# A change to a kernel

A Trainium2 kernel in raw Bass. Each change is traced through the code before it is run; then its result is given, and at the end why.

## The inputs

From the reference program:

~~~python
kernel_name = 'mk_pixart_seq_d2_seqx_r8_b7dfe6'
~~~

The reference program's inputs, by name, type and shape:

~~~text
x: float32 [16, 128, 128]
ctx_1024: float32 [16, 128, 128]
cond_1024: float32 [16, 128]
L0_xcond_Wq: float32 [128, 128]
L0_xcond_bq: float32 [128]
L0_xcond_Wkv: float32 [128, 256]
L0_xcond_bkv: float32 [256]
L0_xcond_Wp: float32 [128, 128]
L0_xcond_bp: float32 [128]
L0_xcond_Wss_q: float32 [128, 256]
L0_xcond_bss_q: float32 [256]
L0_xcond_Wss_kv: float32 [128, 256]
L0_xcond_bss_kv: float32 [256]
L1_xcond_W_mod: float32 [128, 768]
L1_xcond_b_mod: float32 [768]
L1_xcond_W_qkv: float32 [128, 384]
L1_xcond_b_qkv: float32 [384]
L1_xcond_W_proj: float32 [128, 128]
L1_xcond_b_proj: float32 [128]
L1_xcond_W_qc: float32 [128, 128]
L1_xcond_b_qc: float32 [128]
L1_xcond_W_kvc: float32 [128, 256]
L1_xcond_b_kvc: float32 [256]
L1_xcond_W_cproj: float32 [128, 128]
L1_xcond_b_cproj: float32 [128]
L1_xcond_W_mlp1: float32 [128, 512]
L1_xcond_b_mlp1: float32 [512]
L1_xcond_W_mlp2: float32 [512, 128]
L1_xcond_b_mlp2: float32 [128]
~~~

## The kernel

This version passes the check below. Parts that the changes do not touch are left out, as marked.

~~~python
from contextlib import ExitStack
import concourse.bass as bass
from concourse import mybir
F32 = mybir.dt.float32
BF16 = mybir.dt.bfloat16
U32 = mybir.dt.uint32
ALU = mybir.AluOpType
ACT = mybir.ActivationFunctionType
AX = mybir.AxisListType
CROSS0, SELF1, CROSS1 = range(3)
LAYERS = 3
EPS = (1e-5, 1e-6, 1e-6, 1e-6)
B, T, H = 16, 128, 128
HEADS = 16
D = H // HEADS
PAIRS = HEADS // 2
HALF = 64
MLP = 4
UNITS = LAYERS * B
PER = 4
GROUPS = UNITS // PER
MLP_GROUPS = B // PER
TOK = PER * T
CHUNK = HEADS // 2
CP = CHUNK // 2
Q_PART = (0, 0, 0, 1, 1, 2)
K_PART = (0, 1, 2, 0, 1, 0)
TERMS = len(Q_PART)
SROWS = TERMS * D
MROWS = SROWS + 2
STACKS = 3
MOVES = 2 * TERMS
MISC = 3
R_Q, R_K, R_V = (0, 3, 6), (1, 4, 7), (2, 5, 8)
R_SSQ, R_SSKV, R_MOD, R_MLP1, ROWS = 9, 11, 13, 19, 23
M_SCALE = (0, 5, None, 7)
M_SHIFT = (1, 4, None, 6)
M_KV_SCALE, M_KV_SHIFT = 2, 3
def build(nc, x, ctx_1024, cond_1024, L0_xcond_Wq, L0_xcond_bq, L0_xcond_Wkv, L0_xcond_bkv,
# ... lines 40 to 47 left out
    def row(v):
        return v.rearrange("(r n) -> r n", n=H)
    with ExitStack() as stack:
        def sb(name, shape, dt=F32):
            return stack.enter_context(nc.sbuf_tensor(name, shape, dt))
        def sem(name):
            return stack.enter_context(nc.semaphore(name))
        score_ps = stack.enter_context(nc.psum_tensor("score_ps", [128, 2, 512], F32))
        keyed_ps = stack.enter_context(nc.psum_tensor("keyed_ps", [128, 2, 512], F32))
        attn_ps = stack.enter_context(nc.psum_tensor("attn_ps", [128, 512], F32))
        misc_ps = stack.enter_context(nc.psum_tensor("misc_ps", [128, MISC, 512], F32))
        xs = sb("xs", [T, B, H])
# ... lines 60 to 64 left out
        w1, w2 = sb("w1", [H, MLP * H]), sb("w2", [H, MLP, H])
        w_qk = sb("w_qk", [H, LAYERS, 2, H])
        brow, brow_p = sb("brow", [ROWS, H]), sb("brow_p", [ROWS, H])
        bcol, bcol_p = sb("bcol", [H, ROWS]), sb("bcol_p", [H, ROWS])
        b_out = sb("b_out", [128, 4, H])
        b_gate = sb("b_gate", [128, 2, H])
        c_raw, c_exp, c_sig = sb("c_raw", [B, H]), sb("c_exp", [B, H]), sb("c_sig", [B, H])
        c_silu = sb("c_silu", [B, H])
        c_col, c_rep = sb("c_col", [H, B]), sb("c_rep", [H, B, 128])
        mod = sb("mod", [H, 8, B])
        gate = sb("gate", [128, B, 2, H])
        ident, ident_b = sb("ident", [128, 128]), sb("ident_b", [128, 128], BF16)
# ... lines 77 to 83 left out
        rest = sb("rest", [128, 2, TOK])
        stack_q = sb("stack_q", [128, STACKS, PAIRS, TOK], BF16)
        stack_k = sb("stack_k", [128, STACKS, PAIRS, TOK], BF16)
        values = sb("values", [T, STACKS, PER, HEADS, D + 1])
        neg_max = sb("neg_max", [T, 2, 2, PAIRS])
        max_parts = sb("max_parts", [T, 2, 2, 2, PAIRS], BF16)
        max_rows = sb("max_rows", [2 * HEADS, 2, T], BF16)
        probs = sb("probs", [T, 3, CHUNK * T])
        r_sum = sb("r_sum", [T, 2, HEADS])
        attn = sb("attn", [T, 2, H])
        attn_t = sb("attn_t", [H, 2, T])
        x_bias = sb("x_bias", [T, 2, H])
        branch = sb("branch", [T, 2, H])
        mlp_in = sb("mlp_in", [H, B, T])
        hidden = sb("hidden", [H, 2, MLP, 4 * T])
        mlp_out = sb("mlp_out", [T, 2, 4, H])
        loaded = {n: sem("loaded_" + n) for n in (
            "cond", "brow", "wss", "wmod", "wA", "wB", "wC", "w1", "w2", "bout")}
        x_in = [sem(f"x_in{i}") for i in range(4)]
        c_in = [sem(f"c_in{i}") for i in range(4)]
        consts_ready, stack_ones, values_ones = sem("consts_ready"), sem("stack_ones"), sem("values_ones")
# ... lines 105 to 110 left out
        qk_ps, hi_ready, rest_ready, split_ready = sem("qk_ps"), sem("hi_ready"), sem("rest_ready"), sem("split_ready")
# ... lines 112 to 115 left out
            sem("score_done"), sem("max_done"), sem("max_split"), sem("max_ps"), sem("max_row_ready"))
        max_landed = [sem(f"max_landed{i}") for i in range(4)]
        keyed_done, probs_ready, attn_done = sem("keyed_done"), sem("probs_ready"), sem("attn_done")
        sum_inv, attn_ready, attn_t_ps, attn_t_ready = (
            sem("sum_inv"), sem("attn_ready"), sem("attn_t_ps"), sem("attn_t_ready"))
        proj_ps, branch_added, x_bias_ready, gated = (
            sem("proj_ps"), sem("branch_added"), sem("x_bias_ready"), sem("gated"))
        hidden_ps, hidden_ready, mlp_ps, mlp_biased, mlp_gated = (
            sem("hidden_ps"), sem("hidden_ready"), sem("mlp_ps"), sem("mlp_biased"), sem("mlp_gated"))
        x_final, stored = sem("x_final"), sem("stored")
        block = stack.enter_context(nc.Block())
        FIRST, LAST = -10, UNITS + 5
        def unit(u):
            return 0 <= u < UNITS
        def front_at(tick, step):
            g, left = divmod(tick - step + 10, PER)
            return g if left == 0 and 0 <= g < GROUPS + MLP_GROUPS and (g < GROUPS or step < 2) else None
        def layer(g):
            return g // (B // PER)
        def batches(g):
            b = PER * (g % (B // PER))
            return b, b + PER
        NORMS = [(g, n) for g in range(GROUPS + MLP_GROUPS) for n in range(2)
                 if n == 0 or layer(g) in (CROSS0, CROSS1)]
        def norms_to(g, n):
            return NORMS.index((g, n)) + 1
        def stat_steps_to(g, n):
            return sum(1 if (layer(a), m) == (CROSS1, 1) else 2 * PER + 1 for a, m in NORMS[:norms_to(g, n)])
        def at_tick(tick):
            g1, g2, g3 = (front_at(tick, i) for i in (1, 2, 3))
            return ([("norm", g1, 0)] * (g1 is not None)
                    + [("norm", g2, 1)] * (g2 is not None and (g2, 1) in NORMS)
                    + [("k", g3)] * (g3 is not None) + [("gate", tick)] * (0 <= tick < B)
                    + [("q", g2)] * (g2 is not None) + [("v", g3)] * (g3 is not None)
                    + [("attn", tick - 1)] * unit(tick - 1) + [("max", tick + 2)] * unit(tick + 2)
                    + [("proj", tick - 1)] * unit(tick - 1))
        MISC_ORDER = [("bias",), ("mod",)] + [use for tick in range(FIRST, LAST) for use in at_tick(tick)]
        read_by = {"bias": lambda: (bias_cols, 3), "mod": lambda: (mod_ready, 2),
                   "norm": lambda g, n: (normed_t_ready, norms_to(g, n)),
                   "q": lambda g: (rest_ready, 2 * g + 1), "k": lambda g: (rest_ready, 2 * g + 2),
                   "v": lambda g: (v_ready, g + 1), "gate": lambda b: (gate_ready, b + 1),
                   "attn": lambda u: (attn_t_ready, u + 1), "max": lambda u: (max_row_ready, u + 1),
                   "proj": lambda u: (branch_added, u + 1)}
        def misc(*use):
            return misc_ps[:, MISC_ORDER.index(use) % MISC, :]
        def q_in_place(eng, g):
            eng.wait_ge(q_landed[g % STACKS], 16 * MOVES * (g // STACKS + 1))
        def k_in_place(eng, g):
            eng.wait_ge(k_landed[g % STACKS], 16 * MOVES * (g // STACKS + 1))
        def max_rows_landed(eng, u):
            eng.wait_ge(max_landed[u % 4], 32 * (u // 4 + 1))
        @block.sync
        def _(sp):
            for i in range(4):
                sp.dma_start(xs[:, 4 * i:4 * i + 4, :], x_d[:, 4 * i:4 * i + 4, :]).then_inc(x_in[i], 16)
                sp.dma_start(cs[:, 4 * i:4 * i + 4, :], ctx_d[:, 4 * i:4 * i + 4, :]).then_inc(c_in[i], 16)
                if i == 0:
                    sp.dma_start(wq0[:, :], L0_xcond_Wq).then_inc(loaded["wA"], 16)
                    sp.dma_start(wkv0[:, :], L0_xcond_Wkv).then_inc(loaded["wA"], 16)
                    sp.dma_start(wp0[:, :], L0_xcond_Wp).then_inc(loaded["wA"], 16)
            sp.dma_start(wqkv[:, :], L1_xcond_W_qkv).then_inc(loaded["wB"], 16)
            sp.dma_start(wproj[:, :], L1_xcond_W_proj).then_inc(loaded["wB"], 16)
            sp.dma_start(wqc[:, :], L1_xcond_W_qc).then_inc(loaded["wC"], 16)
            sp.dma_start(wkvc[:, :], L1_xcond_W_kvc).then_inc(loaded["wC"], 16)
            sp.dma_start(wcproj[:, :], L1_xcond_W_cproj).then_inc(loaded["wC"], 16)
            sp.dma_start(w1[:, :], L1_xcond_W_mlp1).then_inc(loaded["w1"], 16)
            sp.dma_start(w2[:, :, :], L1_xcond_W_mlp2.rearrange("(c p) n -> p c n", p=H)).then_inc(loaded["w2"], 16)
            def move_parts(g, n, parity):
                if parity == 0:
                    sp.wait_ge(hi_ready, 2 * g + n + 1)
                    sp.wait_ge(split_ready, 2 * (2 * g + n + 1))
                    if n == 1:
                        sp.wait_ge(stack_ones, min(g, STACKS - 1) + 1)
                    if g >= STACKS:
                        sp.wait_ge(keyed_done, 2 * PER * (g - STACKS + 1))
                at = HALF * parity
                dst, part, landed = ((stack_q, Q_PART, q_landed), (stack_k, K_PART, k_landed))[n]
                for t in range(TERMS):
                    sp.dma_start(dst[at + D * t:at + D * (t + 1), g % STACKS, :, :],
                                 parts[at:at + HALF, n, part[t], :]).then_inc(landed[g % STACKS], 16)
            def move_max(u):
                sp.wait_ge(max_row_ready, u + 1)
                if u >= PER * STACKS:
                    sp.wait_ge(keyed_done, 2 * (u - PER * STACKS) + 2)
                j = u % PER
                for e in range(2):
                    sp.dma_start(stack_q[HALF * e + SROWS:HALF * e + MROWS, u // PER % STACKS, :, T * j:T * (j + 1)],
                                 max_rows[2 * PAIRS * e:2 * PAIRS * (e + 1), u % 2, :]).then_inc(max_landed[u % 4], 16)
            for tick in range(FIRST, LAST):
                if unit(tick + 2):
                    move_max(tick + 2)
                for step in (3, 4, 5, 6):
                    if front_at(tick, step) is not None:
                        move_parts(front_at(tick, step), (step - 3) // 2, (step - 3) % 2)
            for q in range(4):
                sp.wait_ge(x_final, q + 1)
                sp.dma_start(out_d[:, 4 * q:4 * q + 4, :], xs[:, 4 * q:4 * q + 4, :]).then_inc(stored, 16)
            sp.wait_ge(stored, 16 * 4)
        @block.tensor
        def _(pe):
            misc_taken = [0]
            def take_misc(*use):
                n = misc_taken[0]
                assert MISC_ORDER[n] == use
                if n >= MISC:
                    kind, *which = MISC_ORDER[n - MISC]
                    pe.wait_ge(*read_by[kind](*which))
                misc_taken[0] += 1
                return misc(*use)
            def setup():
                pe.wait_ge(consts_ready, 4)
                pe.wait_ge(loaded["brow"], 16 * 9)
                pe.wait_ge(rows_permuted, 1)
                ps = take_misc("bias")
                pe.transpose(ps[:, 0:ROWS], brow[:, :], ident[0:ROWS, 0:ROWS])
                pe.transpose(ps[:, 32:32 + ROWS], brow_p[:, :], ident[0:ROWS, 0:ROWS])
                pe.wait_ge(cond_step, 3)
                pe.transpose(ps[:, 64:64 + B], c_silu[:, :], ident[0:B, 0:B]).then_inc(setup_ps, 1)
                pe.wait_ge(bias_cols, 3)
                pe.wait_ge(loaded["wss"], 32)
                pe.wait_ge(loaded["wmod"], 16)
                ps = take_misc("mod")
                blocks = [wssq[:, 0:H], wssq[:, H:2 * H], wsskv[:, 0:H], wsskv[:, H:2 * H]]
                blocks += [wmod[:, i * H:(i + 1) * H] for i in (0, 1, 3, 4)]
                for m, w in enumerate(blocks):
                    mm = pe.matmul(ps[:, B * m:B * (m + 1)], w, c_col[:, :], start=True, stop=True)
                mm.then_inc(setup_ps, 1)
            def gates(b):
                if b == 0:
                    pe.wait_ge(cond_rep, 1)
                ps = take_misc("gate", b)
                w = wmod[:, :].rearrange("k (a n) -> k a n", n=H)[:, 2:6:3, :]
                pe.matmul(ps[:, 0:2 * H], c_rep[:, b, :], w, start=True, stop=True).then_inc(gate_ps, 1)
            def transpose_normed(g, n):
                pe.wait_ge(normed_ready, norms_to(g, n))
                ps = take_misc("norm", g, n)
                for j in range(PER):
                    mm = pe.transpose(ps[:, j * T:(j + 1) * T], normed[:, n, j, :], ident[:, :])
                mm.then_inc(normed_ps, 1)
# ... lines 255 to 270 left out
            def scores(u, c):
                g, j, n = u // PER, u % PER, 2 * u + c
                if c == 0 and j == 0:
                    q_in_place(pe, g)
                    k_in_place(pe, g)
                if n >= 1:
                    pe.wait_ge(max_done, n)
                cols = slice(T * j, T * (j + 1))
                for a in range(CP):
                    for e in range(2):
                        rows = slice(HALF * e, HALF * e + SROWS)
                        mm = pe.matmul(score_ps[:, e, a * T:(a + 1) * T],
                                       stack_q[rows, g % STACKS, CP * c + a, cols],
                                       stack_k[rows, g % STACKS, CP * c + a, cols], start=True, stop=True)
                mm.then_inc(score_done, 1)
            def turn_max(u):
                pe.wait_ge(max_split, 2 * (u + 1))
                ps = take_misc("max", u)
                pe.transpose(ps[0:2 * HEADS, 0:T // 2].bitcast(BF16),
                             max_parts[:, u % 2, :, :, :].rearrange("t e i p -> t (e i p)"),
                             ident_b[:, :]).then_inc(max_ps, 1)
            def keyed_scores(u, c):
# ... lines 293 to 298 left out
                for a in range(CP):
                    for e in range(2):
                        rows = slice(HALF * e, HALF * e + MROWS)
                        mm = pe.matmul(keyed_ps[:, e, a * T:(a + 1) * T],
                                       stack_k[rows, g % STACKS, CP * c + a, cols],
                                       stack_q[rows, g % STACKS, CP * c + a, cols], start=True, stop=True)
                mm.then_inc(keyed_done, 1)
            def attend(u, c):
                n = 2 * u + c
                if c == 0 and u % PER == 0:
                    pe.wait_ge(v_ready, u // PER + 1)
                    if u < PER * STACKS:
                        pe.wait_ge(values_ones, 1)
                pe.wait_ge(probs_ready, n + 1)
                if c == 0 and u >= 1:
                    pe.wait_ge(attn_ready, u)
                for a in range(CP):
                    for e in range(2):
                        h = 2 * (CP * c + a) + e
                        mm = pe.matmul(attn_ps[:, h * (D + 1):(h + 1) * (D + 1)],
                                       probs[:, n % 3, (CP * e + a) * T:(CP * e + a + 1) * T],
                                       values[:, u // PER % STACKS, u % PER, h, :], start=True, stop=True)
                mm.then_inc(attn_done, 1)
            def turn_attn(u):
                pe.wait_ge(attn_ready, u + 1)
                pe.transpose(take_misc("attn", u)[:, 0:T], attn[:, u % 2, :], ident[:, :]).then_inc(attn_t_ps, 1)
            def project_out(u):
                w = (wp0, wproj, wcproj)[u // B]
                if u % B == 0:
                    pe.wait_ge(loaded[("wA", "wB", "wC")[u // B]], (48, 32, 48)[u // B])
                pe.wait_ge(attn_t_ready, u + 1)
                pe.matmul(take_misc("proj", u)[:, 0:H], attn_t[:, u % 2, :], w[:, :], start=True, stop=True).then_inc(proj_ps, 1)
            def mlp_up(q):
                if q == 0:
                    pe.wait_ge(loaded["w1"], 16)
                pe.wait_ge(normed_t_ready, norms_to(GROUPS + q, 0))
                for c in range(MLP):
                    n = MLP * q + c
                    if n >= 2:
                        pe.wait_ge(hidden_ready, n - 1)
                    else:
                        pe.wait_ge(probs_ready, 2 * UNITS)
                    pe.matmul(keyed_ps[:, n % 2, :], w1[:, c * H:(c + 1) * H],
                              mlp_in[:, 4 * q:4 * q + 4, :], start=True, stop=True).then_inc(hidden_ps, 1)
            def mlp_down(q):
                if q == 0:
                    pe.wait_ge(loaded["w2"], 16)
                pe.wait_ge(hidden_ready, MLP * (q + 1))
                if q >= 2:
                    pe.wait_ge(mlp_biased, q - 1)
                for j in range(4):
                    for c in range(MLP):
                        mm = pe.matmul(score_ps[:, q % 2, j * H:(j + 1) * H], hidden[:, q % 2, c, j * T:(j + 1) * T],
                                       w2[:, c, :], start=(c == 0), stop=(c == MLP - 1))
                mm.then_inc(mlp_ps, 1)
            setup()
            for tick in range(FIRST, LAST):
                g1, g2, g3 = (front_at(tick, i) for i in (1, 2, 3))
# ... lines 357 to 371 left out
                    scores(tick + 2, 1)
                if 0 <= tick < B:
                    gates(tick)
                if unit(tick):
                    attend(tick, 0)
                if g2 is not None:
                    project_qk(g2, 0)
# ... lines 379 to 383 left out
                    turn_max(tick + 2)
                if unit(tick - 1):
                    project_out(tick - 1)
            for q in range(5):
                if q < 4:
                    mlp_up(q)
                if q >= 1:
                    mlp_down(q - 1)
        @block.scalar
        def _(act):
            act.dma_start(c_raw[:, :], cond_1024).then_inc(loaded["cond"], 16)
            for r, b in ((R_Q[0], L0_xcond_bq), (R_K[0], L0_xcond_bkv), (R_Q[1], L1_xcond_b_qkv),
                         (R_Q[2], L1_xcond_b_qc), (R_K[2], L1_xcond_b_kvc), (R_SSQ, L0_xcond_bss_q),
                         (R_SSKV, L0_xcond_bss_kv), (R_MOD, L1_xcond_b_mod), (R_MLP1, L1_xcond_b_mlp1)):
                act.dma_start(brow[r:r + b.shape[0] // H, :], row(b)).then_inc(loaded["brow"], 16)
            act.dma_start(wssq[:, :], L0_xcond_Wss_q).then_inc(loaded["wss"], 16)
            act.dma_start(wsskv[:, :], L0_xcond_Wss_kv).then_inc(loaded["wss"], 16)
            act.dma_start(wmod[:, :], L1_xcond_W_mod).then_inc(loaded["wmod"], 16)
            for i, b in enumerate((L0_xcond_bp, L1_xcond_b_proj, L1_xcond_b_cproj, L1_xcond_b_mlp2)):
                act.dma_start(b_out[:, i, :], row(b).broadcast_to([128, H])).then_inc(loaded["bout"], 16)
            for i in range(2):
                r = 2 + 3 * i
                act.dma_start(b_gate[:, i, :], row(L1_xcond_b_mod)[r:r + 1, :].broadcast_to([128, H])).then_inc(loaded["bout"], 16)
            act.wait_ge(loaded["cond"], 16)
            act.activation(c_exp[:, :], c_raw[:, :], ACT.Exp, scale=-1.0).then_inc(cond_exp, 1)
            def modulate(g, n):
                s = layer(g)
                act.wait_ge(normed_ps, norms_to(g, n))
                if g >= 1 and s < LAYERS:
                    act.wait_ge(v_ps, g)
                    act.wait_ge(qk_ps, 2 * g + n)
                if g == 0:
                    act.wait_ge(mod_ready, 4)
                ps = misc("norm", g, n)
                if s == CROSS1:
                    act.activation(normed_t[:, n, :, :].rearrange("h j t -> h (j t)"), ps, ACT.Copy).then_inc(normed_t_ready, 1)
                    return
                scale, shift = (M_KV_SCALE, M_KV_SHIFT) if n else (M_SCALE[s], M_SHIFT[s])
                for j, b in enumerate(range(*batches(g))):
                    dst = mlp_in[:, b, :] if s == LAYERS else normed_t[:, n, j, :]
                    last = act.activation(dst, ps[:, j * T:(j + 1) * T], ACT.Identity,
                                          bias=mod[:, shift, b:b + 1], scale=mod[:, scale, b:b + 1])
                last.then_inc(normed_t_ready, 1)
            def first_part(g, n):
                s = layer(g)
                act.wait_ge(qk_ps, 2 * g + n + 1)
                if g >= 1:
                    (q_in_place, k_in_place)[n](act, g - 1)
# ... lines 432 to 434 left out
                act.activation(parts[:, n, 0, :], misc("qk"[n], g), ACT.Identity,
                               bias=bcol_p[:, r:r + 1]).then_inc(hi_ready, 1)
            def copy_values(g):
                act.wait_ge(v_ps, g + 1)
                if g == 0:
                    act.wait_ge(values_ones, 1)
                if g >= STACKS:
                    act.wait_ge(attn_done, 2 * PER * (g - STACKS + 1))
                act.activation(values[:, g % STACKS, :, :, 0:D],
                               misc("v", g).rearrange("t (j h d) -> t j h d", j=PER, d=D),
                               ACT.Copy).then_inc(v_ready, 1)
            def exponentials(u, c):
                n = 2 * u + c
                act.wait_ge(keyed_done, n + 1)
                if n >= 3:
                    act.wait_ge(attn_done, n - 2)
                act.activation(probs[:, n % 3, :], keyed_ps[:, :, :].rearrange("t e n -> t (e n)"),
                               ACT.Exp, scale=float(D) ** -0.5).then_inc(probs_ready, 1)
            def attn_with_bias(u):
                act.wait_ge(attn_t_ps, u + 1)
                if u >= 2:
                    act.wait_ge(proj_ps, u - 1)
                r = R_V[u // B]
                act.activation(attn_t[:, u % 2, :], misc("attn", u)[:, 0:T], ACT.Identity,
                               bias=bcol[:, r:r + 1]).then_inc(attn_t_ready, 1)
            for tick in range(FIRST, LAST):
                g1, g2, g3 = (front_at(tick, i) for i in (1, 2, 3))
                if unit(tick):
                    exponentials(tick, 0)
                if g1 is not None:
                    modulate(g1, 0)
                if g2 is not None and (g2, 1) in NORMS:
                    modulate(g2, 1)
# ... lines 468 to 474 left out
                    copy_values(g3)
                if unit(tick - 1):
                    attn_with_bias(tick - 1)
            for q in range(4):
                for c in range(MLP):
                    act.wait_ge(hidden_ps, MLP * q + c + 1)
                    if q >= 2 and c == 0:
                        act.wait_ge(mlp_ps, q - 1)
                    act.activation(hidden[:, q % 2, c, :], keyed_ps[:, c % 2, :], ACT.Gelu_apprx_tanh,
                                   bias=bcol[:, R_MLP1 + c:R_MLP1 + c + 1]).then_inc(hidden_ready, 1)
        @block.vector
        def _(dve):
            stat_steps = [0]
            def stat(ins):
                ins.then_inc(stat_step, 1)
                stat_steps[0] += 1
            for i in range(STACKS):
                dve.memset(stack_k[:, i, :, :].rearrange("p a n -> p (a n)").bitcast(U32), 0x3F803F80).then_inc(stack_ones, 1)
            dve.wait_ge(cond_exp, 1)
            dve.tensor_scalar(c_sig[:, :], c_exp[:, :], 1.0, None, ALU.add).then_inc(cond_step, 1)
            dve.wait_ge(cond_step, 1)
            dve.reciprocal(c_exp[:, :], c_sig[:, :]).then_inc(cond_step, 1)
            dve.wait_ge(cond_step, 2)
            dve.tensor_tensor(c_silu[:, :], c_raw[:, :], c_exp[:, :], ALU.mult).then_inc(cond_step, 1)
            dve.wait_ge(setup_ps, 1)
            dve.tensor_copy(bcol[:, :], misc("bias")[:, 0:ROWS]).then_inc(bias_cols, 1)
            dve.tensor_copy(bcol_p[:, :], misc("bias")[:, 32:32 + ROWS]).then_inc(bias_cols, 1)
            dve.tensor_copy(c_col[:, :], misc("bias")[:, 64:64 + B]).then_inc(bias_cols, 1)
            dve.wait_ge(bias_cols, 3)
            dve.wait_ge(setup_ps, 2)
            for m, n, r in ((0, 6, R_SSQ), (6, 2, R_MOD + 3)):
                dve.tensor_tensor(mod[:, m:m + n, :], misc("mod")[:, B * m:B * (m + n)].rearrange("h (m b) -> h m b", b=B),
                                  bcol[:, r:r + n].unsqueeze(2).broadcast_to([H, n, B]), ALU.add).then_inc(mod_ready, 1)
            dve.wait_ge(mod_ready, 2)
            for m, n in ((0, 2), (5, 2)):
                dve.tensor_scalar(mod[:, m:m + 2 * n - 1:2, :], mod[:, m:m + 2 * n - 1:2, :], 1.0, None,
                                  ALU.add).then_inc(mod_ready, 1)
            def norm_input(g, n):
                b0, b1 = batches(g)
                return (cs, c_mv[:, b0:b1, :]) if n else (xs, x_mv)
            def norm_stats(g, n):
                s = layer(g)
                b0, b1 = batches(g)
                src, mv = norm_input(g, n)
                if s == CROSS0:
                    dve.wait_ge((x_in, c_in)[n][g], 16)
                if s in (SELF1, LAYERS) and n == 0:
                    dve.wait_ge(branch_added, B * (s - 1) + b1)
                if s == CROSS1 and n == 0:
                    dve.wait_ge(gated, 2 * b1)
                if (s, n) != (CROSS1, 1):
                    for j in range(PER):
                        stat(dve.bn_stats(stats[:, n, j, :], src[:, b0 + j, :]))
                    dve.wait_ge(stat_step, stat_steps[0])
                    for j in range(PER):
                        stat(dve.bn_aggr(mv[:, j, :], stats[:, n, j, :]))
                    dve.wait_ge(stat_step, stat_steps[0])
                stat(dve.tensor_scalar(var_eps[:, n, :], mv[:, :, 1], EPS[s], None, ALU.add))
                assert stat_steps[0] == stat_steps_to(g, n)
            def normalise(g, n):
                b0, b1 = batches(g)
                src, mv = norm_input(g, n)
                dve.wait_ge(rstd_ready, norms_to(g, n))
                if g >= 1:
                    dve.wait_ge(normed_ps, norms_to(g, n) - 1)
                for j in range(PER):
                    ins = dve.tensor_scalar(normed[:, n, j, :], src[:, b0 + j, :], mv[:, j, 0:1],
                                            rstd[:, n, j:j + 1], ALU.subtract, ALU.mult)
                ins.then_inc(normed_ready, 1)
            def leave_rest(g, n):
                dve.wait_ge(hi_ready, 2 * g + n + 1)
                r = (R_Q, R_K)[n][layer(g)]
                if g >= 1:
                    dve.wait_ge(split_ready, 2 * (2 * (g - 1) + n + 1))
                dve.scalar_tensor_tensor(out=rest[:, n, :], in0=misc("qk"[n], g), scalar=bcol_p[:, r:r + 1],
                                         in1=parts[:, n, 0, :], op0=ALU.add, op1=ALU.subtract).then_inc(rest_ready, 1)
            def row_max(u, c):
                dve.wait_ge(score_done, 2 * u + c + 1)
                if u >= 2 and c == 0:
                    dve.wait_ge(max_split, 2 * (u - 1))
                dve.tensor_reduce(neg_max[:, u % 2, :, CP * c:CP * (c + 1)],
                                  score_ps[:, :, :].rearrange("t e (a k) -> t e a k", k=T), AX.X, ALU.max,
                                  negate=True).then_inc(max_done, 1)
            def copy_max_rows(u):
                dve.wait_ge(max_ps, u + 1)
                if u >= 2:
                    max_rows_landed(dve, u - 2)
                dve.tensor_copy(max_rows[:, u % 2, :], misc("max", u)[0:2 * HEADS, 0:T // 2].bitcast(BF16)).then_inc(max_row_ready, 1)
            def divide(u):
                dve.wait_ge(attn_done, 2 * u + 2)
                o = attn_ps[:, 0:HEADS * (D + 1)].rearrange("t (h d) -> t h d", d=D + 1)
                dve.reciprocal(r_sum[:, u % 2, :], o[:, :, D]).then_inc(sum_inv, 1)
                dve.wait_ge(sum_inv, u + 1)
                if u >= 2:
                    dve.wait_ge(attn_t_ps, u - 1)
                dve.tensor_tensor(attn[:, u % 2, :].rearrange("t (h d) -> t h d", d=D), o[:, :, 0:D],
                                  r_sum[:, u % 2, :].unsqueeze(2).broadcast_to([T, HEADS, D]),
                                  ALU.mult).then_inc(attn_ready, 1)
            def add_branch(u):
                s, b = u // B, u % B
                dve.wait_ge(proj_ps, u + 1)
                if s == SELF1:
                    if b >= 2:
                        dve.wait_ge(gated, 2 * (b - 1))
                    dve.tensor_tensor(branch[:, u % 2, :], misc("proj", u)[:, 0:H], b_out[:, 1, :], ALU.add).then_inc(branch_added, 1)
                else:
                    dve.wait_ge(x_bias_ready, b + 1 + (B if s == CROSS1 else 0))
                    dve.tensor_tensor(xs[:, b, :], misc("proj", u)[:, 0:H], x_bias[:, u % 2, :], ALU.add).then_inc(branch_added, 1)
            def copy_gates(b):
                dve.wait_ge(gate_ps, b + 1)
                if b == 0:
                    dve.wait_ge(loaded["bout"], 16 * 6)
                dve.tensor_tensor(gate[:, b, :, :].rearrange("t a h -> t (a h)"), misc("gate", b)[:, 0:2 * H],
                                  b_gate[:, :, :].rearrange("t a h -> t (a h)"), ALU.add).then_inc(gate_ready, 1)
            for tick in range(FIRST, LAST):
                g0, g1, g2, g3 = (front_at(tick, i) for i in range(4))
                norm = (g0, 0) if g0 is not None else (g1, 1) if (g1, 1) in NORMS else None
                if unit(tick + 2):
                    row_max(tick + 2, 0)
                if unit(tick - 1):
                    divide(tick - 1)
                if norm:
                    norm_stats(*norm)
                if g3 is not None:
# ... lines 599 to 602 left out
                    normalise(*norm)
                if 0 <= tick < B:
                    copy_gates(tick)
                if tick == -3:
                    dve.tensor_copy(c_rep[:, :, :], c_col[:, :].unsqueeze(2).broadcast_to([H, B, 128])).then_inc(cond_rep, 1)
                if g2 is not None:
                    leave_rest(g2, 0)
                if unit(tick + 2):
                    copy_max_rows(tick + 2)
                if unit(tick - 1):
                    add_branch(tick - 1)
            for q in range(4):
                dve.wait_ge(mlp_ps, q + 1)
                if q >= 2:
                    dve.wait_ge(x_final, q - 1)
                dve.tensor_tensor(mlp_out[:, q % 2, :, :], score_ps[:, q % 2, :].rearrange("t (j h) -> t j h", h=H),
                                  b_out[:, 3, :].unsqueeze(1).broadcast_to([T, 4, H]), ALU.add).then_inc(mlp_biased, 1)
                dve.wait_ge(mlp_biased, q + 1)
                dve.tensor_tensor(mlp_out[:, q % 2, :, :], mlp_out[:, q % 2, :, :], gate[:, 4 * q:4 * q + 4, 1, :],
                                  ALU.mult).then_inc(mlp_gated, 1)
                dve.wait_ge(mlp_gated, q + 1)
                dve.tensor_tensor(xs[:, 4 * q:4 * q + 4, :], mlp_out[:, q % 2, :, :], xs[:, 4 * q:4 * q + 4, :],
                                  ALU.add).then_inc(x_final, 1)
        @block.gpsimd
        def _(pool):
            pool.memset(ident[:, :], 0.0).then_inc(consts_ready, 1)
            pool.wait_ge(consts_ready, 1)
            pool.affine_select(out=ident[:, :], in_=ident[:, :], compare_op=ALU.not_equal, fill=1.0, base=0,
                               pattern=[[-1, 128]], channel_multiplier=1).then_inc(consts_ready, 1)
            pool.wait_ge(consts_ready, 2)
            pool.tensor_copy(ident_b[:, :], ident[:, :]).then_inc(consts_ready, 1)
            pool.memset(minus_half[:, :], -0.5).then_inc(consts_ready, 1)
            pool.memset(values[:, :, :, :, :], 1.0).then_inc(values_ones, 1)
            pool.wait_ge(loaded["brow"], 16 * 9)
            pool.tensor_copy(brow_p[:, :].rearrange("r (e d p) -> r e d p", e=2, d=D),
                             brow[:, :].rearrange("r (p e d) -> r e d p", e=2, d=D)).then_inc(rows_permuted, 1)
            def permute_weights(s):
                pool.wait_ge(loaded[("wA", "wB", "wC")[s]], (48, 32, 48)[s])
                for n, w in enumerate(((wq0[:, :], wkv0[:, 0:H]), (wqkv[:, 0:H], wqkv[:, H:2 * H]),
                                       (wqc[:, :], wkvc[:, 0:H]))[s]):
                    pool.tensor_copy(w_qk[:, s, n, :].rearrange("k (e d p) -> k e d p", e=2, d=D),
                                     w.rearrange("k (p e d) -> k e d p", e=2, d=D)).then_inc(w_permuted, 1)
            permute_weights(0)
            def inverse_root(g, n):
                pool.wait_ge(stat_step, stat_steps_to(g, n))
                if g >= 1:
                    pool.wait_ge(normed_ready, norms_to(g, n) - 1)
                pool.tensor_tensor(rstd[:, n, :], var_eps[:, n, :], minus_half[:, :], ALU.pow).then_inc(rstd_ready, 1)
# ... lines 651 to 666 left out
            def add_out_bias(u):
                s, b = u // B, u % B
                if u == 0:
                    pool.wait_ge(loaded["bout"], 16 * 6)
                if s == CROSS0 and b % 4 == 0:
                    pool.wait_ge(x_in[b // 4], 16)
                if s == CROSS1:
                    pool.wait_ge(gated, 2 * (b + 1))
                if u >= 2 and s == CROSS0 or s == CROSS1 and b >= 2:
                    pool.wait_ge(branch_added, u - 1)
                pool.tensor_tensor(x_bias[:, u % 2, :], xs[:, b, :], b_out[:, s, :], ALU.add).then_inc(x_bias_ready, 1)
            def add_gated(u):
                b = u - B
                pool.wait_ge(branch_added, u + 1)
                pool.wait_ge(gate_ready, b + 1)
                pool.tensor_tensor(branch[:, u % 2, :], branch[:, u % 2, :], gate[:, b, 0, :], ALU.mult).then_inc(gated, 1)
                pool.wait_ge(gated, 2 * b + 1)
                pool.tensor_tensor(xs[:, b, :], xs[:, b, :], branch[:, u % 2, :], ALU.add).then_inc(gated, 1)
            for tick in range(FIRST, LAST):
                g0, g1, g2, g3 = (front_at(tick, i) for i in range(4))
# ... lines 687 to 701 left out
_INS = ['x', 'ctx_1024', 'cond_1024', 'L0_xcond_Wq', 'L0_xcond_bq', 'L0_xcond_Wkv', 'L0_xcond_bkv', 'L0_xcond_Wp',
# ... lines 703 to 706 left out
_OUTS = [((16, 128, 128), 'float32')]
def kernel(**inputs):
# ... lines 709 to 714 left out
    for name in _INS:
        a = _np.ascontiguousarray(inputs[name])
        arrays[f"in_{name}_dram"] = a
        args.append(nc.dram_tensor(f"in_{name}_dram", a.shape, _mybir.dt.from_np(a.dtype), kind="ExternalInput").ap())
    for i, (shape, dtype) in enumerate(_OUTS):
        dt = _mybir.dt.from_np(_np.dtype(dtype))
        args.append(nc.dram_tensor(f"out_{i}_dram", shape, dt, kind="ExternalOutput").ap())
# ... lines 722 to 726 left out
~~~

## The check

Each version is built for the chip and then run in the instruction-level simulator with its race detector on. The run must end, and the outputs must be finite and agree with the reference within bounds. A version can fail by a data race, a semaphore race, a deadlock, NaN or inf, wrong values, a read of memory that it has not written, or a refusal by the build. The simulator fills memory that was never written with NaN and refuses most reads of bytes that still belong to an earlier tile.

## Change 1, to the kernel above

~~~diff
--- before.py
+++ after.py
@@ -30,9 +30,10 @@
 MROWS = SROWS + 2
 STACKS = 3
 MOVES = 2 * TERMS
+QUAD = 32
 MISC = 3
 R_Q, R_K, R_V = (0, 3, 6), (1, 4, 7), (2, 5, 8)
-R_SSQ, R_SSKV, R_MOD, R_MLP1, ROWS = 9, 11, 13, 19, 23
+R_SSQ, R_SSKV, R_MOD, R_MLP1, R_MLP2, ROWS = 9, 11, 13, 19, 23, 24
 M_SCALE = (0, 5, None, 7)
 M_SHIFT = (1, 4, None, 6)
 M_KV_SCALE, M_KV_SHIFT = 2, 3
@@ -66,7 +67,7 @@
         w_qk = sb("w_qk", [H, LAYERS, 2, H])
         brow, brow_p = sb("brow", [ROWS, H]), sb("brow_p", [ROWS, H])
         bcol, bcol_p = sb("bcol", [H, ROWS]), sb("bcol_p", [H, ROWS])
-        b_out = sb("b_out", [128, 4, H])
+        b_out = sb("b_out", [128, LAYERS, H])
         b_gate = sb("b_gate", [128, 2, H])
         c_raw, c_exp, c_sig = sb("c_raw", [B, H]), sb("c_exp", [B, H]), sb("c_sig", [B, H])
         c_silu = sb("c_silu", [B, H])
@@ -84,19 +85,20 @@
         rest = sb("rest", [128, 2, TOK])
         stack_q = sb("stack_q", [128, STACKS, PAIRS, TOK], BF16)
         stack_k = sb("stack_k", [128, STACKS, PAIRS, TOK], BF16)
-        values = sb("values", [T, STACKS, PER, HEADS, D + 1])
+        values = sb("values", [T, STACKS, PER, HEADS, QUAD])
         neg_max = sb("neg_max", [T, 2, 2, PAIRS])
         max_parts = sb("max_parts", [T, 2, 2, 2, PAIRS], BF16)
         max_rows = sb("max_rows", [2 * HEADS, 2, T], BF16)
         probs = sb("probs", [T, 3, CHUNK * T])
+        summed = sb("summed", [128, 2, 4, T])
         r_sum = sb("r_sum", [T, 2, HEADS])
         attn = sb("attn", [T, 2, H])
         attn_t = sb("attn_t", [H, 2, T])
         x_bias = sb("x_bias", [T, 2, H])
         branch = sb("branch", [T, 2, H])
-        mlp_in = sb("mlp_in", [H, B, T])
+        mlp_in = c_rep
         hidden = sb("hidden", [H, 2, MLP, 4 * T])
-        mlp_out = sb("mlp_out", [T, 2, 4, H])
+        mlp_t, mlp_out = sb("mlp_t", [H, 2, 4 * T]), sb("mlp_out", [T, 2, 4 * H])
         loaded = {n: sem("loaded_" + n) for n in (
             "cond", "brow", "wss", "wmod", "wA", "wB", "wC", "w1", "w2", "bout")}
         x_in = [sem(f"x_in{i}") for i in range(4)]
@@ -116,12 +118,13 @@
             sem("score_done"), sem("max_done"), sem("max_split"), sem("max_ps"), sem("max_row_ready"))
         max_landed = [sem(f"max_landed{i}") for i in range(4)]
         keyed_done, probs_ready, attn_done = sem("keyed_done"), sem("probs_ready"), sem("attn_done")
+        summed_ready, turned_ps = sem("summed_ready"), sem("turned_ps")
         sum_inv, attn_ready, attn_t_ps, attn_t_ready = (
             sem("sum_inv"), sem("attn_ready"), sem("attn_t_ps"), sem("attn_t_ready"))
         proj_ps, branch_added, x_bias_ready, gated = (
             sem("proj_ps"), sem("branch_added"), sem("x_bias_ready"), sem("gated"))
-        hidden_ps, hidden_ready, mlp_ps, mlp_biased, mlp_gated = (
-            sem("hidden_ps"), sem("hidden_ready"), sem("mlp_ps"), sem("mlp_biased"), sem("mlp_gated"))
+        hidden_ps, hidden_ready, mlp_ps, mlp_t_ready, mlp_turned, mlp_gated = (
+            sem("hidden_ps"), sem("hidden_ready"), sem("mlp_ps"), sem("mlp_t_ready"), sem("mlp_turned"), sem("mlp_gated"))
         x_final, stored = sem("x_final"), sem("stored")
         block = stack.enter_context(nc.Block())
         FIRST, LAST = -10, UNITS + 5
@@ -146,14 +149,17 @@
             return ([("norm", g1, 0)] * (g1 is not None)
                     + [("norm", g2, 1)] * (g2 is not None and (g2, 1) in NORMS)
                     + [("k", g3)] * (g3 is not None) + [("gate", tick)] * (0 <= tick < B)
+                    + [("out", tick - 1)] * unit(tick - 1)
                     + [("q", g2)] * (g2 is not None) + [("v", g3)] * (g3 is not None)
                     + [("attn", tick - 1)] * unit(tick - 1) + [("max", tick + 2)] * unit(tick + 2)
                     + [("proj", tick - 1)] * unit(tick - 1))
         MISC_ORDER = [("bias",), ("mod",)] + [use for tick in range(FIRST, LAST) for use in at_tick(tick)]
+        MISC_ORDER += [("mlp", q) for q in range(4)]
         read_by = {"bias": lambda: (bias_cols, 3), "mod": lambda: (mod_ready, 2),
                    "norm": lambda g, n: (normed_t_ready, norms_to(g, n)),
                    "q": lambda g: (rest_ready, 2 * g + 1), "k": lambda g: (rest_ready, 2 * g + 2),
                    "v": lambda g: (v_ready, g + 1), "gate": lambda b: (gate_ready, b + 1),
+                   "out": lambda u: (attn_ready, u + 1), "mlp": lambda q: (mlp_gated, q + 1),
                    "attn": lambda u: (attn_t_ready, u + 1), "max": lambda u: (max_row_ready, u + 1),
                    "proj": lambda u: (branch_added, u + 1)}
         def misc(*use):
@@ -224,7 +230,7 @@
                 return misc(*use)
             def setup():
                 pe.wait_ge(consts_ready, 4)
-                pe.wait_ge(loaded["brow"], 16 * 9)
+                pe.wait_ge(loaded["brow"], 16 * 10)
                 pe.wait_ge(rows_permuted, 1)
                 ps = take_misc("bias")
                 pe.transpose(ps[:, 0:ROWS], brow[:, :], ident[0:ROWS, 0:ROWS])
@@ -308,17 +314,24 @@
                 if c == 0 and u % PER == 0:
                     pe.wait_ge(v_ready, u // PER + 1)
                     if u < PER * STACKS:
-                        pe.wait_ge(values_ones, 1)
+                        pe.wait_ge(values_ones, 2)
                 pe.wait_ge(probs_ready, n + 1)
                 if c == 0 and u >= 1:
-                    pe.wait_ge(attn_ready, u)
+                    pe.wait_ge(summed_ready, u)
                 for a in range(CP):
                     for e in range(2):
                         h = 2 * (CP * c + a) + e
-                        mm = pe.matmul(attn_ps[:, h * (D + 1):(h + 1) * (D + 1)],
-                                       probs[:, n % 3, (CP * e + a) * T:(CP * e + a + 1) * T],
-                                       values[:, u // PER % STACKS, u % PER, h, :], start=True, stop=True)
+                        at, slot = QUAD * (h % 4), h // 4
+                        mm = pe.matmul(attn_ps[at:at + QUAD, slot * T:(slot + 1) * T],
+                                       values[:, u // PER % STACKS, u % PER, h, :],
+                                       probs[:, n % 3, (CP * e + a) * T:(CP * e + a + 1) * T], start=True, stop=True)
                 mm.then_inc(attn_done, 1)
+            def turn_summed(u):
+                pe.wait_ge(summed_ready, u + 1)
+                ps = take_misc("out", u)
+                for i in range(4):
+                    mm = pe.transpose(ps[:, i * 128:(i + 1) * 128], summed[:, u % 2, i, :], ident[:, :])
+                mm.then_inc(turned_ps, 1)
             def turn_attn(u):
                 pe.wait_ge(attn_ready, u + 1)
                 pe.transpose(take_misc("attn", u)[:, 0:T], attn[:, u % 2, :], ident[:, :]).then_inc(attn_t_ps, 1)
@@ -345,12 +358,17 @@
                     pe.wait_ge(loaded["w2"], 16)
                 pe.wait_ge(hidden_ready, MLP * (q + 1))
                 if q >= 2:
-                    pe.wait_ge(mlp_biased, q - 1)
+                    pe.wait_ge(mlp_t_ready, q - 1)
+                for c in range(MLP):
+                    mm = pe.matmul(score_ps[:, q % 2, :], w2[:, c, :], hidden[:, q % 2, c, :],
+                                   start=(c == 0), stop=(c == MLP - 1))
+                mm.then_inc(mlp_ps, 1)
+            def turn_mlp(q):
+                pe.wait_ge(mlp_t_ready, q + 1)
+                ps = take_misc("mlp", q)
                 for j in range(4):
-                    for c in range(MLP):
-                        mm = pe.matmul(score_ps[:, q % 2, j * H:(j + 1) * H], hidden[:, q % 2, c, j * T:(j + 1) * T],
-                                       w2[:, c, :], start=(c == 0), stop=(c == MLP - 1))
-                mm.then_inc(mlp_ps, 1)
+                    mm = pe.transpose(ps[:, j * H:(j + 1) * H], mlp_t[:, q % 2, j * T:(j + 1) * T], ident[:, :])
+                mm.then_inc(mlp_turned, 1)
             setup()
             for tick in range(FIRST, LAST):
                 g1, g2, g3 = (front_at(tick, i) for i in (1, 2, 3))
@@ -372,6 +390,8 @@
                     scores(tick + 2, 1)
                 if 0 <= tick < B:
                     gates(tick)
+                if unit(tick - 1):
+                    turn_summed(tick - 1)
                 if unit(tick):
                     attend(tick, 0)
                 if g2 is not None:
@@ -384,22 +404,25 @@
                     turn_max(tick + 2)
                 if unit(tick - 1):
                     project_out(tick - 1)
-            for q in range(5):
+            for q in range(6):
                 if q < 4:
                     mlp_up(q)
-                if q >= 1:
+                if 1 <= q < 5:
                     mlp_down(q - 1)
+                if q >= 2:
+                    turn_mlp(q - 2)
         @block.scalar
         def _(act):
             act.dma_start(c_raw[:, :], cond_1024).then_inc(loaded["cond"], 16)
             for r, b in ((R_Q[0], L0_xcond_bq), (R_K[0], L0_xcond_bkv), (R_Q[1], L1_xcond_b_qkv),
                          (R_Q[2], L1_xcond_b_qc), (R_K[2], L1_xcond_b_kvc), (R_SSQ, L0_xcond_bss_q),
-                         (R_SSKV, L0_xcond_bss_kv), (R_MOD, L1_xcond_b_mod), (R_MLP1, L1_xcond_b_mlp1)):
+                         (R_SSKV, L0_xcond_bss_kv), (R_MOD, L1_xcond_b_mod), (R_MLP1, L1_xcond_b_mlp1),
+                         (R_MLP2, L1_xcond_b_mlp2)):
                 act.dma_start(brow[r:r + b.shape[0] // H, :], row(b)).then_inc(loaded["brow"], 16)
             act.dma_start(wssq[:, :], L0_xcond_Wss_q).then_inc(loaded["wss"], 16)
             act.dma_start(wsskv[:, :], L0_xcond_Wss_kv).then_inc(loaded["wss"], 16)
             act.dma_start(wmod[:, :], L1_xcond_W_mod).then_inc(loaded["wmod"], 16)
-            for i, b in enumerate((L0_xcond_bp, L1_xcond_b_proj, L1_xcond_b_cproj, L1_xcond_b_mlp2)):
+            for i, b in enumerate((L0_xcond_bp, L1_xcond_b_proj, L1_xcond_b_cproj)):
                 act.dma_start(b_out[:, i, :], row(b).broadcast_to([128, H])).then_inc(loaded["bout"], 16)
             for i in range(2):
                 r = 2 + 3 * i
@@ -411,7 +434,7 @@
                 act.wait_ge(normed_ps, norms_to(g, n))
                 if g >= 1 and s < LAYERS:
                     act.wait_ge(v_ps, g)
-                    act.wait_ge(qk_ps, 2 * g + n)
+                    act.wait_ge(qk_ps, 2 * g)
                 if g == 0:
                     act.wait_ge(mod_ready, 4)
                 ps = misc("norm", g, n)
@@ -437,7 +460,7 @@
             def copy_values(g):
                 act.wait_ge(v_ps, g + 1)
                 if g == 0:
-                    act.wait_ge(values_ones, 1)
+                    act.wait_ge(values_ones, 2)
                 if g >= STACKS:
                     act.wait_ge(attn_done, 2 * PER * (g - STACKS + 1))
                 act.activation(values[:, g % STACKS, :, :, 0:D],
@@ -450,6 +473,12 @@
                     act.wait_ge(attn_done, n - 2)
                 act.activation(probs[:, n % 3, :], keyed_ps[:, :, :].rearrange("t e n -> t (e n)"),
                                ACT.Exp, scale=float(D) ** -0.5).then_inc(probs_ready, 1)
+            def copy_summed(u):
+                act.wait_ge(attn_done, 2 * u + 2)
+                if u >= 2:
+                    act.wait_ge(turned_ps, u - 1)
+                act.activation(summed[:, u % 2, :, :].rearrange("p s t -> p (s t)"), attn_ps[:, :],
+                               ACT.Copy).then_inc(summed_ready, 1)
             def attn_with_bias(u):
                 act.wait_ge(attn_t_ps, u + 1)
                 if u >= 2:
@@ -461,6 +490,8 @@
                 g1, g2, g3 = (front_at(tick, i) for i in (1, 2, 3))
                 if unit(tick):
                     exponentials(tick, 0)
+                if unit(tick - 1):
+                    copy_summed(tick - 1)
                 if g1 is not None:
                     modulate(g1, 0)
                 if g2 is not None and (g2, 1) in NORMS:
@@ -475,6 +506,12 @@
                     copy_values(g3)
                 if unit(tick - 1):
                     attn_with_bias(tick - 1)
+            def mlp_out_bias(q):
+                act.wait_ge(mlp_ps, q + 1)
+                if q >= 2:
+                    act.wait_ge(mlp_turned, q - 1)
+                act.activation(mlp_t[:, q % 2, :], score_ps[:, q % 2, :], ACT.Identity,
+                               bias=bcol[:, R_MLP2:R_MLP2 + 1]).then_inc(mlp_t_ready, 1)
             for q in range(4):
                 for c in range(MLP):
                     act.wait_ge(hidden_ps, MLP * q + c + 1)
@@ -482,6 +519,9 @@
                         act.wait_ge(mlp_ps, q - 1)
                     act.activation(hidden[:, q % 2, c, :], keyed_ps[:, c % 2, :], ACT.Gelu_apprx_tanh,
                                    bias=bcol[:, R_MLP1 + c:R_MLP1 + c + 1]).then_inc(hidden_ready, 1)
+                if q >= 1:
+                    mlp_out_bias(q - 1)
+            mlp_out_bias(3)
         @block.vector
         def _(dve):
             stat_steps = [0]
@@ -561,8 +601,8 @@
                     max_rows_landed(dve, u - 2)
                 dve.tensor_copy(max_rows[:, u % 2, :], misc("max", u)[0:2 * HEADS, 0:T // 2].bitcast(BF16)).then_inc(max_row_ready, 1)
             def divide(u):
-                dve.wait_ge(attn_done, 2 * u + 2)
-                o = attn_ps[:, 0:HEADS * (D + 1)].rearrange("t (h d) -> t h d", d=D + 1)
+                dve.wait_ge(turned_ps, u + 1)
+                o = misc("out", u).rearrange("t (h d) -> t h d", d=QUAD)
                 dve.reciprocal(r_sum[:, u % 2, :], o[:, :, D]).then_inc(sum_inv, 1)
                 dve.wait_ge(sum_inv, u + 1)
                 if u >= 2:
@@ -583,7 +623,7 @@
             def copy_gates(b):
                 dve.wait_ge(gate_ps, b + 1)
                 if b == 0:
-                    dve.wait_ge(loaded["bout"], 16 * 6)
+                    dve.wait_ge(loaded["bout"], 16 * 5)
                 dve.tensor_tensor(gate[:, b, :, :].rearrange("t a h -> t (a h)"), misc("gate", b)[:, 0:2 * H],
                                   b_gate[:, :, :].rearrange("t a h -> t (a h)"), ALU.add).then_inc(gate_ready, 1)
             for tick in range(FIRST, LAST):
@@ -591,8 +631,6 @@
                 norm = (g0, 0) if g0 is not None else (g1, 1) if (g1, 1) in NORMS else None
                 if unit(tick + 2):
                     row_max(tick + 2, 0)
-                if unit(tick - 1):
-                    divide(tick - 1)
                 if norm:
                     norm_stats(*norm)
                 if g3 is not None:
@@ -603,6 +641,8 @@
                     normalise(*norm)
                 if 0 <= tick < B:
                     copy_gates(tick)
+                if unit(tick - 1):
+                    divide(tick - 1)
                 if tick == -3:
                     dve.tensor_copy(c_rep[:, :, :], c_col[:, :].unsqueeze(2).broadcast_to([H, B, 128])).then_inc(cond_rep, 1)
                 if g2 is not None:
@@ -612,17 +652,15 @@
                 if unit(tick - 1):
                     add_branch(tick - 1)
             for q in range(4):
-                dve.wait_ge(mlp_ps, q + 1)
+                dve.wait_ge(mlp_turned, q + 1)
                 if q >= 2:
                     dve.wait_ge(x_final, q - 1)
-                dve.tensor_tensor(mlp_out[:, q % 2, :, :], score_ps[:, q % 2, :].rearrange("t (j h) -> t j h", h=H),
-                                  b_out[:, 3, :].unsqueeze(1).broadcast_to([T, 4, H]), ALU.add).then_inc(mlp_biased, 1)
-                dve.wait_ge(mlp_biased, q + 1)
-                dve.tensor_tensor(mlp_out[:, q % 2, :, :], mlp_out[:, q % 2, :, :], gate[:, 4 * q:4 * q + 4, 1, :],
-                                  ALU.mult).then_inc(mlp_gated, 1)
+                dve.tensor_tensor(mlp_out[:, q % 2, :].rearrange("t (j h) -> t j h", h=H),
+                                  misc("mlp", q).rearrange("t (j h) -> t j h", h=H),
+                                  gate[:, 4 * q:4 * q + 4, 1, :], ALU.mult).then_inc(mlp_gated, 1)
                 dve.wait_ge(mlp_gated, q + 1)
-                dve.tensor_tensor(xs[:, 4 * q:4 * q + 4, :], mlp_out[:, q % 2, :, :], xs[:, 4 * q:4 * q + 4, :],
-                                  ALU.add).then_inc(x_final, 1)
+                dve.tensor_tensor(xs[:, 4 * q:4 * q + 4, :].rearrange("t j h -> t (j h)"), mlp_out[:, q % 2, :],
+                                  xs[:, 4 * q:4 * q + 4, :].rearrange("t j h -> t (j h)"), ALU.add).then_inc(x_final, 1)
         @block.gpsimd
         def _(pool):
             pool.memset(ident[:, :], 0.0).then_inc(consts_ready, 1)
@@ -632,8 +670,7 @@
             pool.wait_ge(consts_ready, 2)
             pool.tensor_copy(ident_b[:, :], ident[:, :]).then_inc(consts_ready, 1)
             pool.memset(minus_half[:, :], -0.5).then_inc(consts_ready, 1)
-            pool.memset(values[:, :, :, :, :], 1.0).then_inc(values_ones, 1)
-            pool.wait_ge(loaded["brow"], 16 * 9)
+            pool.wait_ge(loaded["brow"], 16 * 10)
             pool.tensor_copy(brow_p[:, :].rearrange("r (e d p) -> r e d p", e=2, d=D),
                              brow[:, :].rearrange("r (p e d) -> r e d p", e=2, d=D)).then_inc(rows_permuted, 1)
             def permute_weights(s):
@@ -643,6 +680,9 @@
                     pool.tensor_copy(w_qk[:, s, n, :].rearrange("k (e d p) -> k e d p", e=2, d=D),
                                      w.rearrange("k (p e d) -> k e d p", e=2, d=D)).then_inc(w_permuted, 1)
             permute_weights(0)
+            pool.memset(values[:, :, :, :, :], 0.0).then_inc(values_ones, 1)
+            pool.wait_ge(values_ones, 1)
+            pool.memset(values[:, :, :, :, D], 1.0).then_inc(values_ones, 1)
             def inverse_root(g, n):
                 pool.wait_ge(stat_step, stat_steps_to(g, n))
                 if g >= 1:
@@ -667,7 +707,7 @@
             def add_out_bias(u):
                 s, b = u // B, u % B
                 if u == 0:
-                    pool.wait_ge(loaded["bout"], 16 * 6)
+                    pool.wait_ge(loaded["bout"], 16 * 5)
                 if s == CROSS0 and b % 4 == 0:
                     pool.wait_ge(x_in[b // 4], 16)
                 if s == CROSS1:
~~~

### Trace

1. The diff, in order.
 - Constants: `QUAD = 32`, `R_MLP2 = 23`, `ROWS = 24`. `b_out` drops to 3 rows.
 - SBUF: `values` has 32 columns per head. `summed` and `mlp_t` are new, `mlp_in = c_rep`, and `mlp_out` is reshaped.
 - Semaphores: `summed_ready`, `turned_ps`, `mlp_t_ready` and `mlp_turned` come in; `mlp_biased` goes.
 - `MISC_ORDER` and `read_by` gain `out` and `mlp`.
 - PE: the `brow` count is 10. `attend` swaps operands into four quadrants. `turn_summed` and `turn_mlp` are added, and `mlp_down` is transposed.
 - ACT: one more brow DMA and one less bout DMA, a `qk_ps` wait of `2 * g`, plus `copy_summed` and `mlp_out_bias`.
 - DVE: `divide` reads a misc bank and moves later; the MLP tail is shorter.
 - Pool: `values` gets two memsets, placed later; the counts are 10 and 5.

2. Space, in bytes per partition. `values` goes from 3·4·16·9·4 = 6912 to 24576. `summed` adds 4096, `mlp_t` 4096 and `bcol`/`bcol_p` 8. `mlp_in` frees 8192 and `b_out` 512. Growth is 17160. Several declarations are left out; with sizes inferred from use, the sum is near 205000 of about 212992 usable. That leaves more than 5 KiB, though the total cannot be formed exactly.

3. Load counts. The brow loop now has 10 tuples, so `16 * 10` is right on both PE and Pool. The bout loads are 3 + 2 = 5, matching `16 * 5`. `R_MLP2` is one row of 128. The transposes land in columns 0:24, 32:56 and 64:80, which are disjoint. No use of `b_out[:, 3, :]` is left.

4. Is the new `attend` legal and correct? lhsT is `values[..., h, :]`, [128 keys, 32]; rhs is probs, [128 keys, 128 queries]; so the output is [32, 128] in `attn_ps[at:at + QUAD, slot * T:...]`. h=0 takes partitions 0-31, columns 0-127; h=7 takes partitions 96-127, slot 1; h=15 takes partitions 96-127, slot 3. All 128×512 are written after c=0 (slots 0,1) and c=1 (slots 2,3). The Trainium skill's TensorE page puts column tiles at output partitions 32j, and its PSUM page lets different column tiles share a bank. Each matmul spans all rows, so no pair of row tiles arises. Nothing accumulates, so bit clearing is harmless.

5. Layout after the turn: slot i transposed gives column 128i + 32(h%4) + d = 32h + d. `divide` splits with `d=QUAD`, reading the sum at D=8 and values at 0:8. Four 128-column fp32 transposes fill exactly one 2 KiB bank. Only one operand of the tensor_tensor is in PSUM.

6. Who writes columns 9..31 and the ones? Pool writes 0.0 everywhere, waits for `values_ones` 1, then writes 1.0 at D. `copy_values(0)` and the first attends wait for 2, and later groups follow on the same queues. Moving the memsets behind `permute_weights(0)` adds only a wait on loads, which need nothing from Pool.

7. Reuse of `attn_ps` and `summed`. `attend(u,0)` waits `summed_ready` ≥ u, i.e. copy of u-1 finished. `copy_summed(u)` waits attn_done 2u+2 and turned_ps u-1, i.e. turn of u-2. For u=2 that is 1; for u=47, 46. Right. The dropped `attn_ready` wait also ordered `r_sum`. It is now covered because `turn_attn(u-1)`, which waits for attn_ready u, precedes `turn_summed(u)` on PE, and `divide(u)` waits on the latter.

8. Could the new misc use close a cycle?
 - Plain tick t<16: gate, out, attn, max, proj. Out waits for max(t+1), attn for proj(t-2), max for gate(t), proj for out(t-1). Each reader comes earlier on its engine.
 - g1 tick: attn waits for the norm, read by `modulate` before `attn_with_bias`.
 - g2 tick: norm(g,1), gate, out, q. Q waits for norm(g,1), whose reader would under the old wait need qk_ps 2g+1, q itself; the new value `2 * g` breaks that.
 - g3 tick: k, gate, out, v. V waits for rest_ready 2g+2, and `leave_rest(g3,1)` comes before `divide`.
 - t=1: k2 waits for gate0, gate1 for q2, out0 for max2, v2 for k2. All reachable.

9. Is `2 * g` enough for `normed_t`? `first_part` waits for 2g+n+1, so q(g-1) and k(g-1) are counts 2g-1 and 2g. V(g-1) is covered by `v_ps` ≥ g. project_qk and project_v are left out, but those counts cover all group g-1 readers.

10. PE blocks in `turn_summed(t-1)` until ACT copies. ACT needs keyed_done 2t+1 and attn_done 2t. The call of `attend(.,1)` is in left-out lines; the increasing n in its semaphores puts it before the printed `attend(tick, 0)`. On DVE, `norm_stats` before `divide` needs branches of older ticks: g=7 at tick 18 needs unit 15, added at tick 16; g=15 at tick 50 needs unit 47, added at tick 48.

11. Does `mlp_in = c_rep` clash? Both are [128,16,128] fp32. The last `gates` is tick 15; the first MLP write is `modulate(12, 0)` at tick 39, behind `normed_ps`, incremented by a later PE transpose. The skill's TensorE page says matmuls complete in program order, so the reads have finished.

12. MLP tail. `w2[:, c, :]` transposed times hidden gives [feature, 512 tokens], accumulated over c in one bank with start at c=0. The bias `bcol[:, 23:24]` is per feature. `mlp_down(2)` waits mlp_t_ready 1; `mlp_out_bias(2)` waits mlp_ps 3 and mlp_turned 1; ACT hidden(2) waits mlp_ps 1. On PE the order is up(1), down(0), up(2), down(1), turn(0), up(3), down(2), turn(1), down(3), turn(2), turn(3). ACT runs hidden(1), bias(0), hidden(2), bias(1), hidden(3), bias(2), bias(3); each wait is met by an earlier item.

13. Tail banks. The final uses are out47, attn47, proj47, norm(15,0), mlp0..3. Mlp0 waits for attn47, mlp1 for proj47, mlp2 for the norm, mlp3 for mlp_gated 1. DVE reads after mlp_turned q+1; `mlp_out` reuse waits x_final q-1. The product and the residual add use matching (j, h) order.

14. Weighing: no fault found. The riskiest new access is the quadrant write into `attn_ps` against the ACT copy, closed by `pe.wait_ge(summed_ready, u)` and `act.wait_ge(attn_done, 2 * u + 2)`. The remaining risk is SBUF room and the left-out issue order. The forecast is a pass.

Verdict before the run: it passes the check (chance of passing: 85 in 100).

### Result

The version passed the check.

## Why change 1 passed

A near version deadlocked:

~~~text
DeadlockException: Deadlock detected!
simulate(): machine quiescent with 13 timeline(s) still parked — deadlock:
  Core 0: ACT waits for PE, PE waits for ACT.
  Core 0: ACT is stuck at I-4629 (Activation, kernel.py:447): qk_ps (Sem136) is 6 and must be >= 7. PE I-1113 (Matmult, kernel.py:267) would add 1, but PE is stuck at it; 17 more instructions would add to it.
  Core 0: PE is stuck at I-1113 (Matmult, kernel.py:267): normed_t_ready (Sem135) is 7 and must be >= 8. ACT I-4632 (Activation, kernel.py:447) would add 1, but comes 3 instructions after I-4629, where ACT is stuck; 16 more instructions would add to it.
[cut]
~~~

From that version to this one:

~~~diff
--- before.py
+++ after.py
@@ -435,5 +435,5 @@
                 if g >= 1 and s < LAYERS:
                     act.wait_ge(v_ps, g)
-                    act.wait_ge(qk_ps, 2 * g + n)
+                    act.wait_ge(qk_ps, 2 * g)
                 if g == 0:
                     act.wait_ge(mod_ready, 4)
~~~

The riskiest point is the misc rotation at tick 4, where `front_at(4, 2)` is 3. The new `out` entry makes the order `("norm", 3, 1)`, `("gate", 4)`, `("out", 3)`, `("q", 3)`. With `MISC = 3`, `q` now takes the bank of `("norm", 3, 1)`, so `take_misc` makes PE wait for `normed_t_ready` ≥ 8.

The near version kept `act.wait_ge(qk_ps, 2 * g + n)`, which is 7 for g=3, n=1. The seventh increment is that same `q`. The message shows this cycle: ACT at I-4629 with `qk_ps` 6 of 7, PE at I-1113 with `normed_t_ready` 7 of 8, and I-4632, the fourth activation of `modulate(3, 1)`, due to supply it.

The change to `2 * g` asks only for 6, which q(2) and k(2) have already given. It still protects `normed_t`: 2g covers q and k of group g-1, and `v_ps` ≥ g covers v.

In the kernel before the change the same `2 * g + n` was harmless. Without `out`, the use three back from `("q", 3)` was `("proj", 2)`, read by DVE. The rule is from the code, and the message confirms it: a bank taker must not wait on a reader that waits for that taker.

The trace in hindsight. The forecast was right. Step 8 decided it: it placed norm(g,1) three uses before q and named the cycle that the old wait would close and `2 * g` opens. Step 9 then showed that the smaller count still covers the readers. Step 2's total near 205000 is a guess over left-out declarations, and the accepted build settles it. Steps 8, 9 and 10 rest partly on left-out lines: the place of `leave_rest(g3, 1)`, the bodies of `project_qk` and `project_v`, and the call of `attend` for c=1. The clean run settles the doubt about issue order in the simulator only; a chip was not run.

To carry over. When a use is added to a rotation of shared PSUM banks, list which earlier use each taker now waits for, and check that this use's reader does not wait, directly or by a too large count, for the taker itself.
